# Tensor engine warm-up matmuls spread over the last pipeline trips and over the wait for the final scatter

A Trainium2 kernel in raw Bass, reviewed for correctness before it was run.

## The reference

~~~python
import numpy as np
import jax
import jax.numpy as jnp
def _softmax(x, axis=-1):
    return jax.nn.softmax(x, axis=axis)
def _gelu(x):
    return jax.nn.gelu(x, approximate=True)
def _silu(x):
    return jax.nn.silu(x)
def _sigmoid(x):
    return jax.nn.sigmoid(x)
def _layernorm(x, axis=-1, eps=1e-05):
    m = jnp.mean(x, axis=axis, keepdims=True)
    v = jnp.var(x, axis=axis, keepdims=True)
    return (x - m) / jnp.sqrt(v + eps)
def _scatter_add(tgt, idx, src, axis=0):
    return tgt.at[idx].add(src)
def _segment_sum(src, seg, n):
    return jax.ops.segment_sum(src, seg, n)
kernel_name = 'mk_xattn_ffn_d1_seqx_r8_f7d8eb'
def setup_inputs(seed: int=0):
    np.random.seed(seed)
    _w = jnp.asarray
    def _rec_inputs():
        import jax
        import jax.numpy as jnp
        _rk = jax.random.key(seed)
        x = 4.136e-05 + 0.9999 * jax.random.normal(jax.random.fold_in(_rk, 1), (32, 56, 128), jnp.float32)
        _lenS = 56 - jax.random.randint(jax.random.fold_in(_rk, 7), (32,), 0, max(1, 56 // 4) + 1, jnp.int32)
        _lenS2 = 1500 - jax.random.randint(jax.random.fold_in(_rk, 8), (32,), 0, max(1, 1500 // 4) + 1, jnp.int32)
        _ctx_1024P = jax.random.normal(jax.random.fold_in(_rk, 11), (32, 16, 128), jnp.float32)
        _ctx_1024c = jax.random.dirichlet(jax.random.fold_in(_rk, 511), 0.3 * jnp.ones((16,), jnp.float32), (32, 1500))
        _ctx_1024t = jnp.einsum('bsk,bkd->bsd', _ctx_1024c, _ctx_1024P)
        _ctx_1024t = _ctx_1024t * jax.lax.rsqrt(jnp.mean(jnp.square(_ctx_1024t)) + 1e-12) * 0.953939
        ctx_1024 = 7.22013e-05 + 1.00017 * (_ctx_1024t + 0.3 * jax.random.normal(jax.random.fold_in(_rk, 611), (32, 1500, 128), jnp.float32))
        _validS = jnp.arange(56)[None, :] < _lenS[:, None]
        _validS2 = jnp.arange(1500)[None, :] < _lenS2[:, None]
        _causal = jnp.tril(jnp.ones((56, 56), dtype=bool))
        mask_BxSxS2_bf1 = jnp.ones((32, 56, 1500), dtype=bool)
        return (x, ctx_1024, mask_BxSxS2_bf1)
    x, ctx_1024, mask_BxSxS2_bf1 = _rec_inputs()
    def _L0_xattn_setup():
        import jax, jax.numpy as jnp
        import numpy as np
        B, T, C, H = (4, 256, 128, 16)
        HD = C // H
        key = jax.random.key(seed)
        ks = jax.random.split(key, 8)
        s = 0.02
        return {'k': jax.random.normal(ks[0], (B, T, C), jnp.float32), 'q': jax.random.normal(ks[1], (B, T, C), jnp.float32), 'v': jax.random.normal(ks[2], (B, T, C), jnp.float32), 'mask': jnp.ones((B, T, T), dtype=bool), 'Wk': jax.random.normal(ks[3], (C, C), jnp.float32) * s, 'bk': jnp.zeros((C,), jnp.float32), 'Wq': jax.random.normal(ks[4], (C, C), jnp.float32) * s, 'bq': jnp.zeros((C,), jnp.float32), 'Wv': jax.random.normal(ks[5], (C, C), jnp.float32) * s, 'bv': jnp.zeros((C,), jnp.float32), 'Wo': jax.random.normal(ks[6], (C, C), jnp.float32) * s, 'bo': jnp.zeros((C,), jnp.float32)}
    _L0_xattn_all = _L0_xattn_setup()
    _L0_xattn_in = {k: v for k, v in _L0_xattn_all.items() if k in ('Wk', 'bk', 'Wq', 'bq', 'Wv', 'bv', 'Wo', 'bo')}
    del _L0_xattn_all
    def _L0_ffn_setup():
        import jax, jax.numpy as jnp
        import numpy as np
        D_MODEL = 128
        FF = 512
        E = 8
        TOP_K = 2
        CAP_FACTOR = 1.25
        B, T = (4, 256)
        def _moe_forward(x, gate_w, gate_b, w1, b1, w2, b2):
            Bb, Tt, d = x.shape
            S = Bb * Tt
            C = int(CAP_FACTOR * S / E)
            xf = x.reshape(S, d)
            logits = xf @ gate_w + gate_b
            probs = jax.nn.softmax(logits, axis=1)
            topk_p, topk_i = jax.lax.top_k(probs, TOP_K)
            topk_pn = topk_p / jnp.sum(topk_p, axis=1, keepdims=True)
            rows = jnp.arange(S)
            w_te = jnp.zeros((S, E), xf.dtype).at[rows[:, None], topk_i].set(topk_pn)
            mask = jnp.zeros((S, E), bool).at[rows[:, None], topk_i].set(True)
            rank = jnp.cumsum(mask.astype(jnp.int32), axis=0)
            slot = jnp.where(mask & (rank <= C), rank - 1, C)
            e_grid = jnp.broadcast_to(jnp.arange(E), (S, E))
            t_grid = jnp.broadcast_to(rows[:, None], (S, E))
            buf = jnp.full((E, C + 1), S, jnp.int32).at[e_grid, slot].set(t_grid)
            idx = buf[:, :C]
            valid = idx < S
            x_pad = jnp.concatenate([xf, jnp.zeros((1, d), xf.dtype)], axis=0)
            xin = x_pad[idx]
            h = jax.nn.relu(jnp.einsum('ecd,edh->ech', xin, w1) + b1[:, None, :])
            out = jnp.einsum('ech,ehd->ecd', h, w2) + b2[:, None, :]
            w_pad = jnp.concatenate([w_te, jnp.zeros((1, E), xf.dtype)], axis=0)
            tok_w = w_pad[idx, jnp.arange(E)[:, None]]
            out = out * jnp.where(valid, tok_w, 0.0)[:, :, None]
            final = jnp.zeros((S + 1, d), xf.dtype).at[idx.reshape(-1)].add(out.reshape(-1, d))[:S]
            return final.reshape(Bb, Tt, d)
        key = jax.random.key(seed)
        ks = jax.random.split(key, 7)
        s = 0.02
        return {'x': jax.random.normal(ks[0], (B, T, D_MODEL), jnp.float32), 'gate_w': jax.random.normal(ks[1], (D_MODEL, E), jnp.float32) * s, 'gate_b': jnp.zeros((E,), jnp.float32), 'w1': jax.random.normal(ks[2], (E, D_MODEL, FF), jnp.float32) * s, 'b1': jnp.zeros((E, FF), jnp.float32), 'w2': jax.random.normal(ks[3], (E, FF, D_MODEL), jnp.float32) * s, 'b2': jnp.zeros((E, D_MODEL), jnp.float32)}
    _L0_ffn_all = _L0_ffn_setup()
    _L0_ffn_in = {k: v for k, v in _L0_ffn_all.items() if k in ('gate_w', 'gate_b', 'w1', 'b1', 'w2', 'b2')}
    del _L0_ffn_all
    return {'x': x, 'ctx_1024': ctx_1024, 'mask_BxSxS2_bf1': mask_BxSxS2_bf1, 'L0_xattn_Wk': _L0_xattn_in['Wk'], 'L0_xattn_bk': _L0_xattn_in['bk'], 'L0_xattn_Wq': _L0_xattn_in['Wq'], 'L0_xattn_bq': _L0_xattn_in['bq'], 'L0_xattn_Wv': _L0_xattn_in['Wv'], 'L0_xattn_bv': _L0_xattn_in['bv'], 'L0_xattn_Wo': _L0_xattn_in['Wo'], 'L0_xattn_bo': _L0_xattn_in['bo'], 'L0_ffn_gate_w': _L0_ffn_in['gate_w'], 'L0_ffn_gate_b': _L0_ffn_in['gate_b'], 'L0_ffn_w1': _L0_ffn_in['w1'], 'L0_ffn_b1': _L0_ffn_in['b1'], 'L0_ffn_w2': _L0_ffn_in['w2'], 'L0_ffn_b2': _L0_ffn_in['b2']}
def reference(x, ctx_1024, mask_BxSxS2_bf1, L0_xattn_Wk, L0_xattn_bk, L0_xattn_Wq, L0_xattn_bq, L0_xattn_Wv, L0_xattn_bv, L0_xattn_Wo, L0_xattn_bo, L0_ffn_gate_w, L0_ffn_gate_b, L0_ffn_w1, L0_ffn_b1, L0_ffn_w2, L0_ffn_b2):
    import jax
    import jax.numpy as jnp
    def _L0_xattn_ref(k, q, v, mask, Wk, bk, Wq, bq, Wv, bv, Wo, bo):
        import jax, jax.numpy as jnp
        import numpy as np
        B, T, C, H = (4, 256, 128, 16)
        HD = C // H
        Bn, Tk, Cn = k.shape
        Tq = q.shape[1]
        hd = Cn // H
        kp = (k @ Wk + bk).reshape(Bn, Tk, H, hd).transpose(0, 2, 1, 3)
        qp = (q @ Wq + bq).reshape(Bn, Tq, H, hd).transpose(0, 2, 1, 3)
        vp = (v @ Wv + bv).reshape(Bn, Tk, H, hd).transpose(0, 2, 1, 3)
        att = jnp.einsum('bhqd,bhkd->bhqk', qp, kp) * (1.0 / jnp.sqrt(jnp.float32(hd)))
        causal = jnp.tril(jnp.ones((Tq, Tk), dtype=bool))
        m = causal[None, None, :, :] & mask[:, None, :, :]
        att = jnp.where(m, att, jnp.float32(-1000000000.0))
        att = jax.nn.softmax(att, axis=-1)
        y = jnp.einsum('bhqk,bhkd->bhqd', att, vp)
        y = y.transpose(0, 2, 1, 3).reshape(Bn, Tq, Cn)
        return y @ Wo + bo
    def _L0_ffn_ref(x, gate_w, gate_b, w1, b1, w2, b2):
        import jax, jax.numpy as jnp
        import numpy as np
        D_MODEL = 128
        FF = 512
        E = 8
        TOP_K = 2
        CAP_FACTOR = 1.25
        B, T = (4, 256)
        def _moe_forward(x, gate_w, gate_b, w1, b1, w2, b2):
            Bb, Tt, d = x.shape
            S = Bb * Tt
            C = int(CAP_FACTOR * S / E)
            xf = x.reshape(S, d)
            logits = xf @ gate_w + gate_b
            probs = jax.nn.softmax(logits, axis=1)
            topk_p, topk_i = jax.lax.top_k(probs, TOP_K)
            topk_pn = topk_p / jnp.sum(topk_p, axis=1, keepdims=True)
            rows = jnp.arange(S)
            w_te = jnp.zeros((S, E), xf.dtype).at[rows[:, None], topk_i].set(topk_pn)
            mask = jnp.zeros((S, E), bool).at[rows[:, None], topk_i].set(True)
            rank = jnp.cumsum(mask.astype(jnp.int32), axis=0)
            slot = jnp.where(mask & (rank <= C), rank - 1, C)
            e_grid = jnp.broadcast_to(jnp.arange(E), (S, E))
            t_grid = jnp.broadcast_to(rows[:, None], (S, E))
            buf = jnp.full((E, C + 1), S, jnp.int32).at[e_grid, slot].set(t_grid)
            idx = buf[:, :C]
            valid = idx < S
            x_pad = jnp.concatenate([xf, jnp.zeros((1, d), xf.dtype)], axis=0)
            xin = x_pad[idx]
            h = jax.nn.relu(jnp.einsum('ecd,edh->ech', xin, w1) + b1[:, None, :])
            out = jnp.einsum('ech,ehd->ecd', h, w2) + b2[:, None, :]
            w_pad = jnp.concatenate([w_te, jnp.zeros((1, E), xf.dtype)], axis=0)
            tok_w = w_pad[idx, jnp.arange(E)[:, None]]
            out = out * jnp.where(valid, tok_w, 0.0)[:, :, None]
            final = jnp.zeros((S + 1, d), xf.dtype).at[idx.reshape(-1)].add(out.reshape(-1, d))[:S]
            return final.reshape(Bb, Tt, d)
        return _moe_forward(x, gate_w, gate_b, w1, b1, w2, b2)
    x = x + _L0_xattn_ref(ctx_1024, _layernorm(x, axis=-1), ctx_1024, mask_BxSxS2_bf1, L0_xattn_Wk, L0_xattn_bk, L0_xattn_Wq, L0_xattn_bq, L0_xattn_Wv, L0_xattn_bv, L0_xattn_Wo, L0_xattn_bo)
    x = x + _L0_ffn_ref(_layernorm(x, axis=-1), L0_ffn_gate_w, L0_ffn_gate_b, L0_ffn_w1, L0_ffn_b1, L0_ffn_w2, L0_ffn_b2)
    return x
_drawn_inputs = setup_inputs
def setup_inputs(seed=0):
    import zlib
    import numpy as np
    out = dict(_drawn_inputs(seed))
    spreads = {'L0_xattn_bk': (0.0, 2.0),
     'L0_xattn_bq': (0.0, 2.0),
     'L0_xattn_bv': (0.0, 0.308),
     'L0_xattn_bo': (0.0, 0.1),
     'L0_ffn_gate_b': (0.0, 0.1),
     'L0_ffn_b1': (0.0, 0.495),
     'L0_ffn_b2': (0.0, 0.1)}
    factors = {'L0_xattn_Wk': 8.0, 'L0_xattn_Wq': 8.0}
    for name, (base, spread) in spreads.items():
        noise = np.random.default_rng([zlib.crc32(name.encode()), seed]).standard_normal(out[name].shape)
        drawn = base * np.exp(spread * noise) if base else spread * noise
        out[name] = jnp.asarray(drawn.astype(out[name].dtype))
    for name, factor in factors.items():
        out[name] = (out[name] * factor).astype(out[name].dtype)
    return out
~~~

## The kernel before

This version passed the check below.

Parts that the change does not touch are left out, as marked.

~~~python
from contextlib import ExitStack
import numpy as np
import concourse.bass as bass
from concourse import mybir
B, S, S2, D = 32, 56, 1500, 128
H, HD = 16, 8
E, FF, TOP_K = 8, 512, 2
CAP = int(1.25 * B * S / E)
SLOT_TILES, SLOT_TILE = 3, 96
SLOTS = SLOT_TILE * SLOT_TILES
PAD = 64
PAIRS = B // 2
GP = 2
GROUPS = PAIRS // GP
GT = GP * 2 * PAD
UNITS = 2 * PAIRS
KEYS = S + 1
HP = H // 2
SLAB, SLABS = 32, 4
SH = SLAB // HD
VW = 2 * (HD + 1)
FC = FF // 128
WEIGHT, TOKEN, LOWER = D, D + E, D + E + 1
REC = D + E + 2
RECS = 3
N_DST = TOP_K * PAIRS * 128
FAR = 8192.0
GONE = -1.0e30
CHUNKS = [(n, 4) for n in range(0, PAIRS, 4)]
KQ = 4
KCH = 25
N_KCH = S2 // KQ // KCH
WARM_START, WARM_SLOTS = 11, 20
CB_BEFORE, CB_VALID, CB_CAUSAL, CB_BASE, CB_ONE = 128, 256, 384, 384 + S, 384 + S + GP * E
CB = CB_ONE + 128
WQK_LAST, WQK_HEAD, WQK_EXPERT, WQK_TOKEN = 2 * D + 3, 2 * D + 3 + E, 2 * D + 3 + E + SH, 2 * D + 3 + 2 * E + SH
WQK = WQK_TOKEN + PAIRS
WVO_GATE, WVO_GB, WVO_BO = 2 * D, 2 * D + E, 2 * D + E + GP * E
WVO = WVO_BO + D
SCALE = float(1.0 / np.sqrt(np.float32(HD)))
def act_order():
    uses = [("k", 0), ("norm", 0), ("q", 0), ("norm", 1), ("qk", 1), ("v", 0), ("norm", 2), ("qk", 2)]
    for g in range(1, GROUPS + 3):
        for kind, t in (("norm", g + 2), ("moe", g - 3), ("v", g), ("y", g - 2), ("qk", g + 2)):
            if 0 <= t < GROUPS:
                uses.append((kind, t))
    return {use: i for i, use in enumerate(uses)}
def post_order():
    uses = [("kept", 0), ("mean", 0)]
    for g in range(1, GROUPS + 3):
        for kind, t in (("mix", 2 * (g - 2) + 1), ("gate", g - 3), ("wo", g - 2), ("rank", g - 3), ("mix", 2 * (g - 1))):
            if 0 <= t < (PAIRS if kind == "mix" else GROUPS):
                uses.append((kind, t))
    return {use: i for i, use in enumerate(uses)}
RING, POST = act_order(), post_order()
def wait(eng, sem, value):
    if value <= 0:
        return
    eng.wait_ge(sem, value)
def hold(eng, passed):
    eng.sem_inc(passed, 1)
def build(nc, x, ctx_t, ctx, mask, wqk, wvo, consts_b, w1, b1, w2, b2, out):
    f32, bf16, i32, u8 = mybir.dt.float32, mybir.dt.bfloat16, mybir.dt.int32, mybir.dt.uint8
    ALU, ACT, X = mybir.AluOpType, mybir.ActivationFunctionType, mybir.AxisListType.X
    add, sub, mult = ALU.add, ALU.subtract, ALU.mult
    with ExitStack() as stack:
        def sb(name, shape, dt=f32):
            return stack.enter_context(nc.sbuf_tensor(name, shape, dt))
        def sem(name):
            return stack.enter_context(nc.semaphore(name))
        def dram(name, shape, dt=f32):
            return nc.dram_tensor(name, shape, dt, kind="Internal").ap()
        slots_d = dram("slots_d", (E * SLOTS, REC))
        choice_d = dram("choice_d", (N_DST, D))
        sums_d = dram("sums_d", (KQ * B, D))
        ident = sb("ident", [128, 128])
        warm = sb("warm", [128, 512], bf16)
        cb = sb("cb", [128, CB], bf16)
        ident_b, before, valid = cb[:, 0:128], cb[:, CB_BEFORE:CB_BEFORE + 128], cb[:, CB_VALID:CB_VALID + 128]
        causal, base_row, one_row_b = cb[:, CB_CAUSAL:CB_CAUSAL + S], cb[0:1, CB_BASE:CB_BASE + GP * E], cb[0:1, CB_ONE:CB]
        wqk_s = sb("wqk_s", [128, WQK])
        bk_s, bv_s = wqk_s[:, 2 * D + 1:2 * D + 2], wqk_s[:, 2 * D + 2:2 * D + 3]
        last_slot, head_of = wqk_s[:, WQK_LAST:WQK_LAST + E], wqk_s[:, WQK_HEAD:WQK_HEAD + SH]
        expert_no, token = wqk_s[:, WQK_EXPERT:WQK_EXPERT + E], wqk_s[:, WQK_TOKEN:WQK]
        bqs = sb("bqs", [128, 1])
        bk_head = sb("bk_head", [128, SH])
        minus_half, minus_one = sb("minus_half", [128, GP]), sb("minus_one", [128, GP])
        one_row = sb("one_row", [1, 128])
        wvo_s = sb("wvo_s", [128, WVO])
        bo_s = wvo_s[:, WVO_BO:WVO]
        b1_s = sb("b1_s", [128, E, FC])
        b2_s = sb("b2_s", [128, E, D])
        xs = sb("xs", [128, PAIRS, D])
        x2 = sb("x2", [128, PAIRS, D])
        ctxT = sb("ctxT", [128, B, PAD])
        m8 = sb("m8", [128, PAIRS, S], u8)
        mc = sb("mc", [128, PAIRS, S], bf16)
        some = sb("some", [128, PAIRS], bf16)
        bias = sb("bias", [128, PAIRS, PAD], bf16)
        rows_kept = sb("rows_kept", [1, 1])
        all_gone = sb("all_gone", [1, 1], i32)
        key_sum = sb("key_sum", [128, D])
        keys_c = sb("keys_c", [128, KCH, D])
        quarter = sb("quarter", [B, KQ, D])
        mean = sb("mean", [B, D])
        stat1, mv1 = sb("stat1", [128, GP, 6]), [sb(f"mv1_{i}", [128, GP, 2]) for i in range(2)]
        ve1, rs1, nb1 = (sb(n, [128, GP]) for n in ("ve1", "rs1", "nb1"))
        xn = sb("xn", [128, GP, D])
        xnT = sb("xnT", [128, GT])
        queries = [sb(f"queries{i}", [128, GT]) for i in range(2)]
        head_keys = [sb(f"head_keys{i}", [128, SH, GT]) for i in range(2)]
        vals = [sb(f"vals{i}", [128, 2 * GP, HP, VW]) for i in range(2)]
        row_max = sb("row_max", [128, GP, H])
        probs = [sb(f"probs{p}", [128, H, PAD]) for p in range(GP)]
        probsT = [sb(f"probsT{p}", [128, HP, 128]) for p in range(GP)]
        rden = sb("rden", [128, GP, H])
        y = sb("y", [128, GP, D])
        yT = sb("yT", [128, GT])
        stat2, mv2 = sb("stat2", [128, GP, 6]), [sb(f"mv2_{i}", [128, GP, 2]) for i in range(2)]
        ve2, rs2 = sb("ve2", [128, GP]), sb("rs2", [128, GP])
        rec = [sb(f"rec{i}", [128, GP, REC]) for i in range(RECS)]
        xn2T = sb("xn2T", [128, GT])
        top = sb("top", [128, GP, E])
        top_i = sb("top_i", [128, GP, E], mybir.dt.uint32)
        gap, ratio, den, weight = sb("gap", [128, GP]), sb("ratio", [128, GP]), sb("den", [128, GP]), sb("weight", [128, TOP_K, GP])
        onehot = sb("onehot", [128, TOP_K, GP, E])
        shares = sb("shares", [128, TOP_K, GP, E])
        taken = sb("taken", [128, GP, E], bf16)
        earlier = sb("earlier", [128, E], bf16)
        over = sb("over", [128, GP, E])
        slot_e = sb("slot_e", [128, GP, E])
        slot_k = sb("slot_k", [128, TOP_K, GP, E])
        slot_i = [sb(f"slot_i{i}", [128, TOP_K, GP], i32) for i in range(2)]
        w1_s = sb("w1_s", [128, E, FF])
        w2_s = sb("w2_s", [128, E, FC, D])
        xg = sb("xg", [SLOT_TILE, E, SLOT_TILES, REC])
        xgT = [sb(f"xgT{i}", [128, SLOTS]) for i in range(2)]
        hid = [sb(f"hid{i}", [128, FC, SLOTS]) for i in range(2)]
        b2w = sb("b2w", [SLOT_TILE, SLOT_TILES, D])
        ow = [sb(f"ow{i}", [SLOT_TILE, SLOT_TILES, D]) for i in range(2)]
        dst_i = [sb(f"dst_i{i}", [SLOT_TILE, SLOT_TILES], i32) for i in range(2)]
        upper = sb("upper", [SLOT_TILE, SLOT_TILES])
        zeros = sb("zeros", [128, E * SLOTS // 128, REC])
        chosen = sb("chosen", [128, TOP_K, PAIRS, D])
        score_p = stack.enter_context(nc.psum_tensor("score_p", [128, 2, 512], f32))
        bank = [score_p[:, i, :] for i in range(2)]
        bank += [stack.enter_context(nc.psum_tensor(f"bank{i}", [128, 512], f32)) for i in range(2, 8)]
        score_b, probT_b, ring_b, post_b = bank[0:2], bank[2:4], bank[4:6], bank[6:8]
        x_in = [sem(f"x_in{i}") for i in range(3)]
        ctx_in = [sem(f"ctx_in{i}") for i in range(3)]
        wqk_in, mask_in, wvo_in, wb_in, consts_in = (sem(n) for n in ("wqk_in", "mask_in", "wvo_in", "wb_in", "consts_in"))
        mean_done, meanT_ev, slow_dma, slow_step = (sem(n) for n in ("mean_done", "meanT_ev", "slow_dma", "slow_step"))
        slots_cleared, choices_cleared, zeros_done, empties_done = (
            sem(n) for n in ("slots_cleared", "choices_cleared", "zeros_done", "empties_done"))
        passed = {n: sem(f"passed_{n}") for n in ("dve", "pool", "act")}
        const_step, warm_done, one_done, bias_step, bias_done, bias_late, bias_gone, probs_clear, vals_clear = (
            sem(n) for n in ("const_step", "warm_done", "one_done", "bias_step", "bias_done", "bias_late", "bias_gone",
                             "probs_clear", "vals_clear"))
        table_in = sem("table_in")
        ident_done, heads_clear, bk_head_done = sem("ident_done"), sem("heads_clear"), sem("bk_head_done")
        flag_step, flag_done, bqs_done = (sem(n) for n in ("flag_step", "flag_done", "bqs_done"))
        stat1_d, mv1_d, ve1_d, rs1_d, nb1_d, xn_d, xbo_d = (
            sem(n) for n in ("stat1_d", "mv1_d", "ve1_d", "rs1_d", "nb1_d", "xn_d", "xbo_d"))
        ring_d, ring_ev, post_d, post_read = (sem(n) for n in ("ring_d", "ring_ev", "post_d", "post_read"))
        score_d, max_d, sub_d, exp_d = (sem(n) for n in ("score_d", "max_d", "sub_d", "exp_d"))
        probT_d, probT_ev, rden_d, y_d = (sem(n) for n in ("probT_d", "probT_ev", "rden_d", "y_d"))
        stat2_d, mv2_d, ve2_d, rs2_d, xn2_d = (sem(n) for n in ("stat2_d", "mv2_d", "ve2_d", "rs2_d", "xn2_d"))
        top_d, onehot_d, gap_d, ratio_d, weigh_step, weigh_d, taken_d, earlier_d, place, slot_d, token_d, lower_d = (
            sem(n) for n in ("top_d", "onehot_d", "gap_d", "ratio_d", "weigh_step", "weigh_d", "taken_d", "earlier_d", "place",
                             "slot_d", "token_d", "lower_d"))
        disp_out = [sem(f"disp_out{i}") for i in range(RECS)]
        w1_in, w2_in = sem("w1_in"), sem("w2_in")
        xg_in = [sem(f"xg_in{e}") for e in range(E)]
        xgT_d, xgT_ev, up_d, hid_a, hid_v = (sem(n) for n in ("xgT_d", "xgT_ev", "up_d", "hid_a", "hid_v"))
        down_d, b2w_d, upper_d, dst_d, ow_d = (sem(n) for n in ("down_d", "b2w_d", "upper_d", "dst_d", "ow_d"))
        comb_out = [sem(f"comb_out{i}") for i in range(2)]
        lower_in = sem("lower_in")
        upper_in = [sem(f"upper_in{c}") for c in range(len(CHUNKS))]
        lower_add, out_d, out_out = (sem(n) for n in ("lower_add", "out_d", "out_out"))
        block = stack.enter_context(nc.Block())
        slots_v = slots_d.rearrange("(e t p) r -> e p t r", t=SLOT_TILES, p=SLOT_TILE)
        choice_v = choice_d.rearrange("(k p n) d -> p k n d", k=TOP_K, p=128)
        w1v = w1.rearrange("e d f -> d e f")
        w2v = w2.rearrange("e (f p) d -> p e f d", p=128)
# ... lines 185 to 206 left out
        def _(sp):
# ... lines 208 to 215 left out
            sp.dma_start(slots_d.rearrange("(p a) r -> p a r", p=128), zeros[:]).then_inc(slots_cleared, 16)
            for k in range(TOP_K):
                sp.dma_start(choice_v[:, k], chosen[:, 0]).then_inc(choices_cleared, 16)
            sp.dma_start(b1_s[:], b1).then_inc(wb_in, 16)
            sp.dma_start(b2_s[:], b2.partition_broadcast(128).rearrange("p (e d) -> p e d", e=E)).then_inc(wb_in, 16)
            sp.dma_start(w1_s[:], w1v).then_inc(w1_in, 16)
            sp.dma_start(w2_s[:], w2v).then_inc(w2_in, 16)
            for i in range(RECS):
                uses = len(range(i, GROUPS, RECS))
                sp.wait_ge(disp_out[i], 16 * TOP_K * GP * uses)
            for e in range(E):
                sp.dma_start(xg[:, e], slots_v[e]).then_inc(xg_in[e], 16)
# ... lines 228 to 236 left out
            sp.wait_ge(slots_cleared, 16)
            sp.wait_ge(choices_cleared, 16 * TOP_K)
        @block.gpsimd
        def _(pool):
# ... lines 241 to 280 left out
            def add_tokens(t):
                wait(pool, disp_out[t % RECS], 16 * TOP_K * GP * (t // RECS))
                gp.tensor_copy(rec[t % RECS][:, :, TOKEN], token[:, GP * t:GP * (t + 1)]).then_inc(token_d, 1)
            def power2(t):
                pool.wait_ge(ve2_d, t + 1)
                wait(pool, xn2_d, GP * t)
                gp.tensor_tensor(rs2[:], ve2[:], minus_half[:], ALU.pow).then_inc(rs2_d, 1)
            def weigh(t):
# ... lines 289 to 296 left out
                pool.wait_ge(weigh_step, 4 * t + 3)
                gp.tensor_tensor(shares[:], onehot[:], weight[:].unsqueeze(3).broadcast_to([128, TOP_K, GP, E]), mult)\
                    .then_inc(weigh_step, 1)
                pool.wait_ge(weigh_step, 4 * t + 4)
                gp.tensor_tensor(rec[t % RECS][:, :, WEIGHT:WEIGHT + E], shares[:, 0], shares[:, 1], add).then_inc(weigh_d, 1)
            def count(t):
                pool.wait_ge(post_d, posted("rank", t))
# ... lines 304 to 306 left out
            def scatter(t):
# ... lines 308 to 310 left out
                pool.wait_ge(weigh_d, t + 1)
                pool.wait_ge(slot_d, t + 1)
                hold(pool, passed["pool"])
                if t == 0:
                    pool.wait_ge(slots_cleared, 16)
                for p in range(GP):
                    for k in range(TOP_K):
                        gp.indirect_dma_start(
                            out=slots_d, out_offset=bass.IndirectOffsetOnAxis(ap=slot_i[t % 2][:, k, p:p + 1], axis=0),
                            in_=rec[t % RECS][:, p, :], in_offset=None, bounds_check=E * SLOTS - 1,
                            oob_is_err=False).then_inc(disp_out[t % RECS], 16)
            def add_bo(t):
                gp.tensor_tensor(x2[:, GP * t:GP * (t + 1), :], xs[:, GP * t:GP * (t + 1), :],
# ... lines 324 to 350 left out
            def send(e, i):
                if e == 0:
                    pool.wait_ge(choices_cleared, 16 * TOP_K)
                pool.wait_ge(dst_d, e + 1)
                for t in range(SLOT_TILES):
# ... lines 356 to 364 left out
        def _(act):
# ... lines 366 to 422 left out
            def exponential(n):
                if not 0 <= n < PAIRS:
                    return
                act.wait_ge(sub_d, n + 1)
                heads = probs[n % GP][:, :, 0:KEYS]
                sc.activation(heads, heads, ACT.Exp).then_inc(exp_d, 1)
# ... lines 429 to 500 left out
        def _(dve):
# ... lines 502 to 526 left out
            def softmax(n):
                if not 0 <= n < PAIRS:
                    return
                p = n % GP
# ... lines 531 to 535 left out
                ve.tensor_tensor(probs[p][:, :, 0:KEYS], heads, row_max[:, p, :].unsqueeze(2).broadcast_to([128, H, KEYS]),
                                 sub).then_inc(sub_d, 1)
            def divide(n):
                t, p = n // GP, n % GP
# ... lines 540 to 558 left out
            def records(t):
                dve.wait_ge(rs2_d, t + 1)
                wait(dve, disp_out[t % RECS], 16 * TOP_K * GP * (t // RECS))
                hold(dve, passed["dve"])
                for p in range(GP):
                    ve.tensor_scalar(rec[t % RECS][:, p, 0:D], x2[:, GP * t + p, :], mv2[t % 2][:, p, 0:1], rs2[:, p:p + 1],
                                     sub, mult).then_inc(xn2_d, 1)
            def choose(t):
# ... lines 567 to 578 left out
                dve.wait_ge(post_read, posted("gate", t))
                ve.tensor_tensor(rec[t % RECS][:, :, LOWER], top_i[:, :, 0], top_i[:, :, 1], ALU.min).then_inc(lower_d, 1)
                wait(dve, weigh_d, t)
                ve.tensor_tensor(onehot[:], expert_no.unsqueeze(1).unsqueeze(1).broadcast_to([128, TOP_K, GP, E]),
                                 top_i[:, :, 0:TOP_K].rearrange("q p k -> q k p").unsqueeze(3)
                                 .broadcast_to([128, TOP_K, GP, E]), ALU.is_equal).then_inc(onehot_d, 1)
                dve.wait_ge(onehot_d, t + 1)
                wait(dve, earlier_d, GP * t + 1)
                ve.tensor_tensor(taken[:], onehot[:, 0], onehot[:, 1], add).then_inc(taken_d, 1)
            def slots(t):
# ... lines 589 to 594 left out
                dve.wait_ge(post_read, posted("rank", t))
                ve.tensor_tensor(slot_k[:], onehot[:], slot_e[:].unsqueeze(1).broadcast_to([128, TOP_K, GP, E]), mult)\
                    .then_inc(place, 1)
                dve.wait_ge(place, 2 * t + 2)
                if t >= 2:
                    dve.wait_ge(disp_out[(t - 2) % RECS], 16 * TOP_K * GP * ((t - 2) // RECS + 1))
                with nc.allow_low_precision(reason="slots are whole numbers, summed in float32"):
                    ve.reduce_sum(slot_i[t % 2][:], slot_k[:], X).then_inc(slot_d, 1)
            def mean_column(batches, last):
                dve.wait_ge(post_d, posted("mean", 0))
# ... lines 605 to 630 left out
            statistics1(1)
            keep(slice(GP, PAIRS), 2)
            dve.wait_ge(bias_step, 4)
            ve.tensor_scalar(bias[:, GP:, S], some[:, GP:], GONE, None, mult).then_inc(bias_gone, 1)
            shift1(1)
            softmax(0)
            dve.wait_ge(post_d, posted("kept", 0))
            ve.reduce_sum(rows_kept[:], post("kept", 0)[0:1, 0:PAIRS], X).then_inc(post_read, 1)
            dve.wait_ge(post_read, posted("kept", 0))
            ve.tensor_scalar(all_gone[:], rows_kept[:], B * S - 0.5, None, ALU.is_lt).then_inc(flag_done, 1)
# ... lines 641 to 672 left out
            def expert(e, i):
# ... lines 674 to 678 left out
                wait(dve, comb_out[i], 16 * SLOT_TILES * (e // 2))
                ve.tensor_scalar(upper[:], xg[:, e, :, LOWER], e - 0.5, float(PAIRS * 128), ALU.is_lt, mult)\
                    .then_inc(upper_d, 1)
                dve.wait_ge(upper_d, e + 1)
# ... lines 683 to 705 left out
        def _(pe):
# ... lines 707 to 712 left out
                return post(kind, t)
            def transposes(to, tiles):
                for p in range(GP):
                    last = tr(to[:, 128 * p:128 * (p + 1)], tiles[:, p, 0:D], ident[:])
                return last
            def keep_warm(n):
                for _ in range(n):
                    mm(bank[0], warm[:, 0:128], warm[:], start=True, stop=True)
            def norm(t):
                pe.wait_ge(xn_d, GP * (t + 1))
                transposes(take_ring("norm", t), xn).then_inc(ring_d, 1)
            def project_queries(to):
                return mm(to[:, 0:GT], wqk_s[:, 0:D], xnT[:], start=True, stop=True)
            def project_keys(to, t, first):
                pe.wait_ge(tile_in(ctx_in, t), 16)
                return mm(to[:, first:first + 2 * GP * S], wqk_s[:, D:2 * D], ctxT[:, 2 * GP * t:2 * GP * (t + 1), 0:S],
                          start=True, stop=True)
            def project(t):
                pe.wait_ge(ring_ev, filled("norm", t))
                to = take_ring("qk", t)
                project_queries(to)
                project_keys(to, t, GT).then_inc(ring_d, 1)
            def values(t):
                if t == 0:
                    pe.wait_ge(wvo_in, 16)
                pe.wait_ge(meanT_ev, 1 if t < 2 else 2)
                to = take_ring("v", t)
                for p in range(GP):
                    n = GP * t + p
                    last = mm(to[:, D * p:D * (p + 1)], ctxT[:, 2 * n:2 * n + 2].rearrange("c j k -> c (j k)"),
                              wvo_s[:, 0:D], start=True, stop=True)
                last.then_inc(ring_d, 1)
            def score_heads(i):
                return score_b[i].rearrange("q (h k) -> q h k", k=PAD)[:, :, 0:KEYS]
            def lay_bias(n, i, heads):
                mm(score_heads(i)[:, heads, :], ident_b,
                   bias[:, n, 0:KEYS].unsqueeze(1).broadcast_to([128, heads.stop - heads.start, KEYS]),
                   start=True, stop=False, skip_group_check=True)
            def scores(n):
                if not 0 <= n < PAIRS:
                    return
                t = n // GP
                if n == 0:
                    pe.wait_ge(consts_in, 16)
                    pe.wait_ge(bias_done, 2)
                    pe.wait_ge(heads_clear, 2)
                if n == GP:
                    pe.wait_ge(bias_late, 1)
                    pe.wait_ge(bias_gone, 1)
                wait(pe, sub_d, n)
                lay_bias(n, 0, slice(0, 2 * SH))
                lay_bias(n, 1, slice(0, SH))
                if n % GP == 0:
                    pe.wait_ge(ring_ev, filled("qk" if t else "q", t))
                for half, width in ((0, PAD), (1, PAD // 2)):
                    if half:
                        lay_bias(n, 1, slice(SH, 2 * SH))
                    heads = slice(SH * half, SH * (half + 1))
                    for rows in range(0, 2 * PAD, width):
                        first = 128 * (n % GP) + PAD * (rows // PAD)
                        asked = slice(128 * (n % GP) + rows, 128 * (n % GP) + rows + width)
                        for i in range(2):
                            lanes = slice(SLAB * (2 * i + half), SLAB * (2 * i + half + 1))
                            last = mm(score_heads(i)[rows:rows + width, heads, :], queries[t % 2][lanes, asked],
                                      head_keys[t % 2][lanes, :, first:first + KEYS], start=False, stop=True,
                                      skip_group_check=True)
                last.then_inc(score_d, 1)
            def transpose_probs(u):
                if not 0 <= u < UNITS:
                    return
                p, i = u // 2 % GP, u % 2
                if u == 0:
                    pe.wait_ge(probs_clear, GP)
                pe.wait_ge(exp_d, u // 2 + 1)
                wait(pe, probT_ev, u - 1)
                for h in range(4):
                    hp = 4 * i + h
                    last = tr(probT_b[i][:, 128 * h:128 * (h + 1)],
                              probs[p][:, 2 * hp:2 * hp + 2, :].rearrange("q h k -> q (h k)"), ident[:])
                last.then_inc(probT_d, 1)
            def mix(n):
                if not 0 <= n < PAIRS:
                    return
                t, p = n // GP, n % GP
                pe.wait_ge(probT_ev, 2 * n + 2)
                pe.wait_ge(ring_ev, filled("v", t))
                to = take_post("mix", n)
                for hp in range(HP):
                    for j in range(2):
                        last = mm(to[PAD * j:PAD * (j + 1), VW * hp:VW * (hp + 1)],
                                  probsT[p][:, hp, PAD * j:PAD * (j + 1)], vals[t % 2][:, GP * p + j, hp, :],
                                  start=True, stop=True, skip_group_check=True)
                last.then_inc(post_d, 1)
            def turn_y(t):
                pe.wait_ge(post_read, posted("mix", GP * t + 1))
                transposes(take_ring("y", t), y).then_inc(ring_d, 1)
            def turn_moe(t):
                pe.wait_ge(xn2_d, GP * (t + 1))
                transposes(take_ring("moe", t), rec[t % RECS]).then_inc(ring_d, 1)
            def output(t):
                pe.wait_ge(ring_ev, filled("y", t))
                to = take_post("wo", t)
                for p in range(GP):
                    last = mm(to[:, 128 * p:128 * (p + 1)], yT[:, 128 * p:128 * (p + 1)], wvo_s[:, D:2 * D],
                              start=True, stop=True)
                last.then_inc(post_d, 1)
            def gate(t):
                pe.wait_ge(ring_ev, filled("moe", t))
                to = take_post("gate", t)
                mm(to[:, 0:GP * E], one_row[:], wvo_s[0:1, WVO_GB:WVO_GB + GP * E], start=True, stop=False,
                   skip_group_check=True)
                for p in range(GP):
                    last = mm(to[:, E * p:E * (p + 1)], xn2T[:, 128 * p:128 * (p + 1)],
                              wvo_s[:, WVO_GATE:WVO_GATE + E], start=False, stop=True, skip_group_check=True)
                last.then_inc(post_d, 1)
            def ranks(t):
                pe.wait_ge(taken_d, t + 1)
                pe.wait_ge(earlier_d, GP * t + 1)
                to = take_post("rank", t)[:, 0:GP * E]
                mm(to, before, taken[:].rearrange("q p e -> q (p e)"), start=True, stop=False, skip_group_check=True)
                mm(to, one_row_b, base_row, start=False, stop=False, skip_group_check=True)
                mm(to[:, E:2 * E], valid, taken[:, 0, :], start=False, stop=False, skip_group_check=True)
                mm(to, valid, earlier[:].unsqueeze(1).broadcast_to([128, GP, E]), start=False, stop=True,
                   skip_group_check=True).then_inc(post_d, 1)
            pe.wait_ge(warm_done, 1)
            keep_warm(WARM_START)
            pe.wait_ge(wqk_in, 16)
            project_keys(take_ring("k", 0), 0, 0).then_inc(ring_d, 1)
            pe.wait_ge(ident_done, 1)
            norm(0)
            pe.wait_ge(ring_ev, filled("norm", 0))
            project_queries(take_ring("q", 0)).then_inc(ring_d, 1)
            scores(0)
            pe.wait_ge(bias_step, 4)
            mm(post("kept", 0)[0:1, 0:PAIRS], valid[:, 0:1], some[:], start=True, stop=True).then_inc(post_d, 1)
            norm(1)
            project(1)
            pe.wait_ge(mean_done, 1)
            tr(post("mean", 0)[:, 0:B], mean[:], ident[0:B, 0:B]).then_inc(post_d, 1)
            scores(1)
            values(0)
            transpose_probs(0)
            transpose_probs(1)
            norm(2)
            project(2)
            for g in range(1, GROUPS + 3):
                if 0 <= g + 2 < GROUPS:
                    norm(g + 2)
                mix(GP * (g - 2) + 1)
                scores(GP * g)
                if 0 <= g - 3 < GROUPS:
                    turn_moe(g - 3)
                if 0 <= g < GROUPS:
                    values(g)
                transpose_probs(4 * (g - 1) + 2)
                if 0 <= g - 3 < GROUPS:
                    gate(g - 3)
                if 0 <= g - 2 < GROUPS:
                    turn_y(g - 2)
                transpose_probs(4 * (g - 1) + 3)
                if 0 <= g + 2 < GROUPS:
                    project(g + 2)
                if 0 <= g - 2 < GROUPS:
                    output(g - 2)
                scores(GP * g + 1)
                if 0 <= g - 3 < GROUPS:
                    ranks(g - 3)
                mix(GP * (g - 1))
                transpose_probs(4 * g)
                transpose_probs(4 * g + 1)
            def transpose_slots(e, i):
                pe.wait_ge(xg_in[e], 16)
                wait(pe, xgT_ev, e - 1)
                for t in range(SLOT_TILES):
                    last = tr(bank[4 + i][:, SLOT_TILE * t:SLOT_TILE * (t + 1)], xg[:, e, t, 0:D],
                              ident[0:SLOT_TILE, 0:SLOT_TILE])
                last.then_inc(xgT_d, 1)
            def expert(e, i):
                if e == 0:
                    pe.wait_ge(w1_in, 16)
                pe.wait_ge(xgT_ev, e + 1)
                wait(pe, hid_a, 2 * e)
                wait(pe, hid_v, 2 * e)
                for f in range(FC):
                    mm(bank[f][:, 0:SLOTS], w1_s[:, e, 128 * f:128 * (f + 1)], xgT[i][:], start=True, stop=True)\
                        .then_inc(up_d, 1)
                if e + 1 < E:
                    transpose_slots(e + 1, 1 - i)
                if e == 0:
                    pe.wait_ge(w2_in, 16)
                wait(pe, ow_d, SLOT_TILES * (e - 1))
                if e < E - 1:
                    for f in range(FC):
                        pe.wait_ge(hid_v if f % 2 else hid_a, 2 * e + 1 + f // 2)
                        for t in range(SLOT_TILES):
                            last = mm(down(e, t), hid[i][:, f, SLOT_TILE * t:SLOT_TILE * (t + 1)], w2_s[:, e, f, :],
                                      start=(f == 0 and t == 0), stop=(f == FC - 1), skip_group_check=True)
                            if f == FC - 1:
                                last.then_inc(down_d, 1)
                else:
                    for t in range(SLOT_TILES):
                        for f in range(FC):
                            if t == 0:
                                pe.wait_ge(hid_v if f % 2 else hid_a, 2 * e + 1 + f // 2)
                            last = mm(down(e, t), hid[i][:, f, SLOT_TILE * t:SLOT_TILE * (t + 1)], w2_s[:, e, f, :],
                                      start=(f == 0), stop=(f == FC - 1))
                        last.then_inc(down_d, 1)
            keep_warm(WARM_SLOTS)
            transpose_slots(0, 0)
            for e in range(E):
                expert(e, e % 2)
def kernel(x, ctx_1024, mask_BxSxS2_bf1, L0_xattn_Wk, L0_xattn_bk, L0_xattn_Wq, L0_xattn_bq, L0_xattn_Wv,
           L0_xattn_bv, L0_xattn_Wo, L0_xattn_bo, L0_ffn_gate_w, L0_ffn_gate_b, L0_ffn_w1, L0_ffn_b1,
           L0_ffn_w2, L0_ffn_b2):
    import concourse.bacc as bacc
    from concourse.bass_utils import run_bass_kernel_spmd
    def by_pair(a):
        a = np.asarray(a)
        padded = np.zeros((B, PAD, a.shape[2]), a.dtype)
        padded[:, 0:S] = a
        return padded.reshape(PAIRS, 2, PAD, a.shape[2]).transpose(1, 2, 0, 3).reshape(2 * PAD, PAIRS, a.shape[2])
    ctx_1024 = np.asarray(ctx_1024)
    ctx_t = np.zeros((D, B, PAD), ctx_1024.dtype)
    ctx_t[:, :, 0:S] = ctx_1024[:, 0:S].transpose(2, 0, 1)
    p, c = np.arange(128)[:, None], np.arange(128)[None, :]
    row_ok = p % PAD < S
    base = SLOTS * np.arange(E)[None, :]
    wqk = np.concatenate([np.asarray(L0_xattn_Wq), np.asarray(L0_xattn_Wk), np.asarray(L0_xattn_bq)[:, None],
                          np.asarray(L0_xattn_bk)[:, None], np.asarray(L0_xattn_bv)[:, None],
                          np.where(row_ok, base + CAP - 0.5, -FAR), p % SLAB // HD == np.arange(SH)[None, :],
                          np.broadcast_to(np.arange(E)[None, :], (128, E)),
                          p * PAIRS + np.arange(PAIRS)[None, :]], 1).astype(np.float32)
    wvo = np.concatenate([np.asarray(L0_xattn_Wv), np.asarray(L0_xattn_Wo), np.asarray(L0_ffn_gate_w),
                          np.broadcast_to(np.tile(np.asarray(L0_ffn_gate_b), GP), (128, GP * E)),
                          np.broadcast_to(np.asarray(L0_xattn_bo), (128, D))], 1)
    consts_b = np.concatenate([p == c, (c > p) & row_ok, (c >= 0) & row_ok, np.arange(S)[None, :] <= p % PAD,
                               np.broadcast_to(np.tile(base, GP), (128, GP * E)), np.ones((128, 128))], 1)\
        .astype(mybir.dt.np(mybir.dt.bfloat16))
    arrays = {
        "x": by_pair(x), "ctx_t": ctx_t, "ctx": ctx_1024,
        "mask": by_pair(np.asarray(mask_BxSxS2_bf1)[:, :, 0:S].view(np.uint8)),
        "wqk": wqk, "wvo": wvo, "consts_b": consts_b,
        "w1": np.asarray(L0_ffn_w1),
        "b1": np.asarray(L0_ffn_b1).reshape(E, FC, 128).transpose(2, 0, 1),
        "w2": np.asarray(L0_ffn_w2), "b2": np.asarray(L0_ffn_b2).reshape(E * D),
    }
    nc = bacc.Bacc("TRN2", target_bir_lowering=False, num_devices=1)
    ins, feed = [], {}
    for name, a in arrays.items():
        a = np.ascontiguousarray(a)
        feed[f"{name}_in"] = a
        ins.append(nc.dram_tensor(f"{name}_in", a.shape, mybir.dt.from_np(a.dtype), kind="ExternalInput").ap())
    out = nc.dram_tensor("out", (128, PAIRS, D), mybir.dt.float32, kind="ExternalOutput").ap()
    build(nc, *ins, out)
    rows = run_bass_kernel_spmd(nc, [feed], core_ids=[0]).results[0]["out"]
    return np.ascontiguousarray(rows.reshape(2, PAD, PAIRS, D).transpose(2, 0, 1, 3).reshape(B, PAD, D)[:, 0:S])
~~~

## The change

The single burst of `keep_warm(WARM_SLOTS)` before the expert phase is replaced by several bursts placed where the tensor engine would otherwise sit idle: in the three draining trips of the main loop, and in three steps before the first expert. The bursts write to `bank[0]`, which is free once the last softmax has read its scores. Two new waits, on `slot_d` and on the last dispatch semaphore, time the later bursts to the slot computation and to the first landing of the last scatter, so that the clock is still high when the expert matmuls begin.

~~~diff
--- before.py
+++ after.py
@@ -29,9 +29,10 @@
 CHUNKS = [(n, 4) for n in range(0, PAIRS, 4)]
 KQ = 4
 KCH = 25
 N_KCH = S2 // KQ // KCH
-WARM_START, WARM_SLOTS = 11, 20
+WARM_START, WARM_TURN, WARM_GATE, WARM_RANK = 11, (2, 4, 12), 2, (4, 6, 8)
+WARM_LAST, WARM_SCATTER, WARM_LANDING = 5, 14, 22
 CB_BEFORE, CB_VALID, CB_CAUSAL, CB_BASE, CB_ONE = 128, 256, 384, 384 + S, 384 + S + GP * E
 CB = CB_ONE + 128
 WQK_LAST, WQK_HEAD, WQK_EXPERT, WQK_TOKEN = 2 * D + 3, 2 * D + 3 + E, 2 * D + 3 + E + SH, 2 * D + 3 + 2 * E + SH
 WQK = WQK_TOKEN + PAIRS
@@ -859,10 +860,16 @@
                 if 0 <= g + 2 < GROUPS:
                     norm(g + 2)
                 mix(GP * (g - 2) + 1)
                 scores(GP * g)
+                if g == GROUPS:
+                    pe.wait_ge(sub_d, PAIRS)
+                if g >= GROUPS:
+                    keep_warm(WARM_TURN[g - GROUPS])
                 if 0 <= g - 3 < GROUPS:
                     turn_moe(g - 3)
+                if g >= GROUPS:
+                    keep_warm(WARM_GATE)
                 if 0 <= g < GROUPS:
                     values(g)
                 transpose_probs(4 * (g - 1) + 2)
                 if 0 <= g - 3 < GROUPS:
@@ -874,8 +881,10 @@
                     project(g + 2)
                 if 0 <= g - 2 < GROUPS:
                     output(g - 2)
                 scores(GP * g + 1)
+                if g >= GROUPS:
+                    keep_warm(WARM_RANK[g - GROUPS])
                 if 0 <= g - 3 < GROUPS:
                     ranks(g - 3)
                 mix(GP * (g - 1))
                 transpose_probs(4 * g)
@@ -916,9 +925,13 @@
                                 pe.wait_ge(hid_v if f % 2 else hid_a, 2 * e + 1 + f // 2)
                             last = mm(down(e, t), hid[i][:, f, SLOT_TILE * t:SLOT_TILE * (t + 1)], w2_s[:, e, f, :],
                                       start=(f == 0), stop=(f == FC - 1))
                         last.then_inc(down_d, 1)
-            keep_warm(WARM_SLOTS)
+            keep_warm(WARM_LAST)
+            pe.wait_ge(slot_d, GROUPS)
+            keep_warm(WARM_SCATTER)
+            pe.wait_ge(disp_out[(GROUPS - 1) % RECS], 16 * TOP_K * GP * (GROUPS - 1) // RECS + 16)
+            keep_warm(WARM_LANDING)
             transpose_slots(0, 0)
             for e in range(E):
                 expert(e, e % 2)
 def kernel(x, ctx_1024, mask_BxSxS2_bf1, L0_xattn_Wk, L0_xattn_bk, L0_xattn_Wq, L0_xattn_bq, L0_xattn_Wv,
~~~

## The check

The check is the build for the chip, then a run in the instruction-level simulator with its race detector on. The run must end, and the outputs must be finite and agree with the reference within bounds. The ways it can end:

A. it passes
B. a data race: two accesses to the same memory (SBUF, PSUM or DRAM) that nothing orders, a PSUM bank conflict among them
C. a semaphore race: a wait that different increments can meet, or an increment or clear that is not ordered with a wait and can change what the wait sees
D. deadlock or hang: instructions wait on each other for ever, whether the build finds the cycle, the simulator stops, or the run times out
E. NaN or inf turns up in an output or on the way
F. wrong values: finite, but they differ from the reference by more than the check allows
G. a read of memory that was never written or still holds another tile's data, or an access out of bounds
H. the build refuses the kernel: no space, an operand or instruction that the hardware rules do not allow, or a check of the builder such as low-precision accumulation
I. the chip stops the program with an error

## The review, before the run

The change adds dummy matmuls into `bank[0]` and three waits on the tensor engine. No numeric path changes, so the risks are the bank and the waits.

**`bank[0]` in the draining trips.** `bank[0]` is `score_b[0]`. Its last real writer is `scores(15)`, in trip g=7. Its last reader is the DVE subtraction of `softmax(15)`, which carries `.then_inc(sub_d, 1)`. At g=8 `scores(16)` returns at once, and the new `pe.wait_ge(sub_d, PAIRS)` stands before the first burst. It waits for 16 of exactly 16 increments, so that read is ordered. The bursts of g=9 and g=10 follow on the same queue. Rings and posts use banks 4 to 7, and the transposed probabilities use banks 2 and 3. Safe.

**`bank[0]` before the experts.** The next real writer is `expert(0)` with `mm(bank[f]...)`, on the same engine and with `start=True`. The old code had the same sequence. Safe.

**Deadlock on `sub_d`.** The wait stands where `scores(GP*g)` already waited for `sub_d` ≥ 2g in earlier trips, ahead of `turn_moe(g-3)`. A DVE order that served g=7 should serve g=8 too. `transpose_probs(30)` needed `exp_d` ≥ 16, and so `sub_d` ≥ 16, later in that trip anyway. Low risk, although the DVE loop is not shown.

**Indices.** g runs from 1 to 10, so `g - GROUPS` is 0, 1 or 2. `WARM_TURN` and `WARM_RANK` have three entries each. `warm` is covered by the early `warm_done` wait.

**`slot_d`.** `slots(t)` increments it once per group, eight in all, in DVE order. The wait for 8 comes after `ranks(7)` was issued. `slots(7)` needs `disp_out[2]` at 128, which groups 2 and 5 supply without further help from the tensor engine. Safe.

**The dispatch semaphore.** The new line is `pe.wait_ge(disp_out[(GROUPS - 1) % RECS], 16 * TOP_K * GP * (GROUPS - 1) // RECS + 16)`.

- The index is 7 % 3 = 1. Groups 1, 4 and 7 increment this semaphore by 64 each, so it runs to 192.
- The multiplication precedes the `//`: 448 // 3 = 149, plus 16 gives 165. The neighbouring code writes `16 * TOP_K * GP * (t // RECS)`, which would have given 128 + 16 = 144.
- The count is reachable, since 128 + 3×16 = 176. It does not hang.
- Group 7 issues four `indirect_dma_start` calls, two pairs by two choices, each with `.then_inc(disp_out[t % RECS], 16)` and no wait between them. All four can be in flight together.
- A threshold of 165 is met by any three of the four, and 144 would be met by any one. The Trainium skill's page on DMA says that DMAs on the same queue do not finish in a guaranteed order, and that an intermediate count on a shared semaphore does not tell which data has landed.

The visible older waits on this semaphore ask for whole groups: 64·k in `add_tokens`, `records` and `slots`, and the full total in the SP loop. The loads on `xg_in[e]` and `upper_in[c]`, which are awaited one by one, have their own semaphores. The new wait is the one in view that stops inside a group.

No data depends on this wait. `transpose_slots` is still guarded by `xg_in[e]`, and SP issues those loads only after full `disp_out` totals. The values therefore stay right, but a detector that checks which increments can meet a wait has reason to object here. This line deserves the least trust. For the change to pass, DMAs of the gpsimd queue would at least have to be taken as completing in order.

**Numerics and build.** The warm matmuls are the old shape, one bank of 512 columns. Nothing reads them, and no memory is added.

Chances: A 22, B 4, C 66, D 3, E 0, F 1, G 1, H 3, I 0.

Forecast: C.

## The result

The version failed with a semaphore race.

~~~text
SemaphoreRace: PE (I-3049) waits for semaphore $175 disp_out1 >= 165, which can be met by Pool (I-517) (incremented it to 144), Pool (I-520) (incremented it to 160), Pool (I-523) (incremented it to 176) and also by Pool (I-520) (incremented it to 160), Pool (I-523) (incremented it to 176), Pool (I-526) (incremented it to 192): on hardware the wait may pass after either.
~~~

## The repair

A later version passed the same check. Against the failing version:

~~~diff
--- before.py
+++ after.py
@@ -25,19 +25,19 @@
 RECS = 3
 N_DST = TOP_K * PAIRS * 128
 FAR = 8192.0
 GONE = -1.0e30
 CHUNKS = [(n, 4) for n in range(0, PAIRS, 4)]
 KQ = 4
 KCH = 25
 N_KCH = S2 // KQ // KCH
 WARM_START, WARM_TURN, WARM_GATE, WARM_RANK = 11, (2, 4, 12), 2, (4, 6, 8)
-WARM_LAST, WARM_SCATTER, WARM_LANDING = 5, 14, 22
+WARM_LAST, WARM_SCATTER, WARM_LANDING = 5, 28, 9
 CB_BEFORE, CB_VALID, CB_CAUSAL, CB_BASE, CB_ONE = 128, 256, 384, 384 + S, 384 + S + GP * E
 CB = CB_ONE + 128
 WQK_LAST, WQK_HEAD, WQK_EXPERT, WQK_TOKEN = 2 * D + 3, 2 * D + 3 + E, 2 * D + 3 + E + SH, 2 * D + 3 + 2 * E + SH
 WQK = WQK_TOKEN + PAIRS
 WVO_GATE, WVO_GB, WVO_BO = 2 * D, 2 * D + E, 2 * D + E + GP * E
 WVO = WVO_BO + D
 SCALE = float(1.0 / np.sqrt(np.float32(HD)))
 def act_order():
     uses = [("k", 0), ("norm", 0), ("q", 0), ("norm", 1), ("qk", 1), ("v", 0), ("norm", 2), ("qk", 2)]
@@ -923,19 +923,19 @@
                         for f in range(FC):
                             if t == 0:
                                 pe.wait_ge(hid_v if f % 2 else hid_a, 2 * e + 1 + f // 2)
                             last = mm(down(e, t), hid[i][:, f, SLOT_TILE * t:SLOT_TILE * (t + 1)], w2_s[:, e, f, :],
                                       start=(f == 0), stop=(f == FC - 1))
                         last.then_inc(down_d, 1)
             keep_warm(WARM_LAST)
             pe.wait_ge(slot_d, GROUPS)
             keep_warm(WARM_SCATTER)
-            pe.wait_ge(disp_out[(GROUPS - 1) % RECS], 16 * TOP_K * GP * (GROUPS - 1) // RECS + 16)
+            pe.wait_ge(disp_out[(GROUPS - 1) % RECS], 16 * TOP_K * GP * len(range((GROUPS - 1) % RECS, GROUPS, RECS)))
             keep_warm(WARM_LANDING)
             transpose_slots(0, 0)
             for e in range(E):
                 expert(e, e % 2)
 def kernel(x, ctx_1024, mask_BxSxS2_bf1, L0_xattn_Wk, L0_xattn_bk, L0_xattn_Wq, L0_xattn_bq, L0_xattn_Wv,
            L0_xattn_bv, L0_xattn_Wo, L0_xattn_bo, L0_ffn_gate_w, L0_ffn_gate_b, L0_ffn_w1, L0_ffn_b1,
            L0_ffn_w2, L0_ffn_b2):
     import concourse.bacc as bacc
     from concourse.bass_utils import run_bass_kernel_spmd
~~~

## Which parts matter

Each of these was run through the same check:

- only the part of the repair at lines 34 to 34 (from `WARM_LAST, WARM_SCATTER, WARM_LANDING = 5, 14, 22`) of the failing version: failed with a semaphore race, as before
- only the part of the repair at lines 932 to 932 (from `pe.wait_ge(disp_out[(GROUPS - 1) % RECS], 16 * TOP_K * GP * (GROUPS - `) of the failing version: passed the check

## Why

The fault is one line, added before the expert phase:

`pe.wait_ge(disp_out[(GROUPS - 1) % RECS], 16 * TOP_K * GP * (GROUPS - 1) // RECS + 16)`

`PAIRS` is 16 and `GP` is 2, so `GROUPS` is 8. With `RECS` equal to 3 the index is 7 % 3 = 1, which names `disp_out1`. In the value, `16 * TOP_K * GP * (GROUPS - 1)` is 448. The floor division gives 149, and adding 16 gives 165, the number in the message.

`scatter(t)` increments `disp_out[t % RECS]`, so `disp_out1` belongs to groups 1, 4 and 7. Each group issues `GP` times `TOP_K`, or four, `indirect_dma_start` calls, each with `.then_inc(disp_out[t % RECS], 16)`. The count is 64 after group 1, 128 after group 4 and 192 after group 7.

The wait for 165 therefore lies inside group 7. The message lists that group's four transfers in program order: I-517 (to 144), I-520 (to 160), I-523 (to 176) and I-526 (to 192). From 128, three transfers of 16 give 176, which meets 165, while two give 160, which does not.

The visible code of `scatter` puts no wait between the four calls, so they may finish in any order. Either I-517, I-520 and I-523 or I-520, I-523 and I-526 can supply the three. These are the two sets the checker names. When the wait passes, the tensor engine cannot tell which transfers may still be in flight.

Evaluating the division first would not have helped by this reasoning. It gives 128 + 16 = 144, which any one of the four transfers could meet; that is not run. The underlying mistake is a threshold that asks for part of a group of unordered transfers sharing one semaphore. The order of the arithmetic only decides whether the part is one transfer or three.

The repair replaces the value with `16 * TOP_K * GP * len(range((GROUPS - 1) % RECS, GROUPS, RECS))`. The range holds 1, 4 and 7, so the value is 64 × 3 = 192, the total of all increments `disp_out1` ever receives. Only one set of increments can meet that: every transfer of all three groups. This is a cure, since the ambiguity itself is gone. The SP loop already waits for the same total, with `uses = len(range(i, GROUPS, RECS))`.

The runs of parts decide which line counts. The replaced wait alone passed. The change to `WARM_LAST, WARM_SCATTER, WARM_LANDING = 5, 28, 9` alone failed with the same race. Those constants move dummy matmuls from after the wait to before it, now that the wait passes later, and the total of the two bursts goes from 36 to 37.

The evidence does not settle which version is faster, or whether the old wait passed at a useful moment. No timing is shown.

## On a chip

The ambiguity is real on a chip: the Trainium skill's page "DMA: Bandwidth & Descriptors" says that a transfer's engines post their increments one by one and that transfers sharing a semaphore can fill each other's count, so the 37 increments above 128 could be spread over all four transfers with none complete. By the code the harm would be limited to the timing of the `keep_warm(WARM_LANDING)` burst, because `transpose_slots` still waits for `xg_in[e]`, which SP's loads raise only after the full `disp_out` totals. No run on a chip is shown.

## The review in hindsight

The review forecast the right letter and named the right line. The deciding step was to compute the threshold as 165, place it between 128 and 192, and state that it "is met by any three of the four". The tool named two such sets of three, the first ending at 176.

It did not stop at finding the count reachable, which speaks against a hang but not against a race. It also did not stop at finding that no data depends on the wait, which speaks against wrong values from it. The comparison with the visible older waits, which all ask for whole groups, pointed the same way. The remaining doubt, whether transfers of the gpsimd queue count as finishing in order, was stated openly and settled by the run: the checker does not take them so.

No real flaw stands out. It could have added that on a chip the count rises in single steps, so a value of 165 need not mean three complete transfers.

## What to carry to other kernels

When a wait is added on a semaphore that several DMAs in flight share, list every increment with its running total and check that only one set of them can meet the threshold. A value that part of a group of unordered transfers can meet fails the check even when the wait serves only timing and no data hangs on it. Wait instead for the full total of the whole group of unordered transfers, computed from the number of uses as the SP loop's wait does here. A reachable count shows at most that the wait can end, not that its meaning is fixed.
